# GroupNorm attention, slice attention and a top-2 expert feed-forward layer

A Trainium2 kernel in Tile, and a series of changes to it. Each change is traced through the code, then its result is given.

The kernel normalises 2304 tokens, runs four-head attention, attends over 64 slices, and sends each token to two of eight experts; `layers` runs a second time only when `bad` reports sums out of range. The `InOrder` wrappers `pe`, `dve`, `act`, `pool` and `sp` pass each wrapped instruction to `tc.keep_in_program_order`, while calls made directly on `nc` may be moved. The expert stage works through slots of 128 rows: `load` gathers token rows and copies one expert's `W1`, `turn` transposes the rows, `first` and `second` are the two matrix products, and a scatter adds the weighted result into `t_d`. Two-tile rings hold the operands, so a reused tile is ordered by its accesses in program order. The first `SURE` = 36 slots run unconditionally and the other seven of `NSL` = 43 run in nested `tc.If` blocks on the slot count `used`.

## The inputs

The reference program's inputs, by name, type and shape:

~~~text
x: float32 [1, 256, 48, 48]
L0_conv_Wq: float32 [256, 256]
L0_conv_bq: float32 [256]
L0_conv_Wk: float32 [256, 256]
L0_conv_bk: float32 [256]
L0_conv_Wv: float32 [256, 256]
L0_conv_bv: float32 [256]
L0_conv_Wo: float32 [256, 256]
L0_conv_bo: float32 [256]
L1_attn_W0: float32 [256, 256]
L1_attn_b0: float32 [256]
L1_attn_Ws: float32 [256, 64]
L1_attn_bs: float32 [64]
L1_attn_Wqkv: float32 [256, 768]
L1_attn_bqkv: float32 [768]
L1_attn_Wout: float32 [256, 256]
L1_attn_bout: float32 [256]
L1_ffn_Wg: float32 [256, 8]
L1_ffn_bg: float32 [8]
L1_ffn_W1: float32 [8, 256, 1024]
L1_ffn_b1: float32 [8, 1024]
L1_ffn_W2: float32 [8, 1024, 256]
L1_ffn_b2: float32 [8, 256]
~~~

## The kernel

This version passes the check below. Parts that the changes do not touch are left out, as marked.

~~~python
from contextlib import ExitStack
from itertools import cycle
import concourse.bass as bass
import concourse.tile as tile
from concourse import mybir
from concourse.masks import make_identity
from concourse._compat import with_exitstack
FP = mybir.dt.float32
AF = mybir.ActivationFunctionType
ALU = mybir.AluOpType
AX = mybir.AxisListType
PSUM = bass.MemoryType.PSUM
P = 128
C = 256
NT = 2304
NTT = NT // P
NH = 4
DK = 64
NF = NH * NT
TG = 256
QB = 2 * TG
NQB = NF // QB
NPAIR = NF // (2 * P)
LOW, HIGH = 1e-12, 1e20
S = 64
H1 = 8
D1 = 32
E = 8
HID = 1024
NHC = HID // P
BIG = 1.5 * 2.0**30
NSL = (2 * NT - E) // P + E
SURE = 2 * NT // P
TBLOCKS = [(t, min(512, NT - t)) for t in range(0, NT, 512)]
def bc(ap, shape):
    return ap.unsqueeze(2).to_broadcast(shape)
class InOrder:
    def __init__(self, tc, engine):
        self.tc, self.engine = tc, engine
    def __getattr__(self, name):
        def issue(*args, **kwargs):
            return self.tc.keep_in_program_order(getattr(self.engine, name)(*args, **kwargs))
        return issue
@with_exitstack
def layers(
    ctx: ExitStack,
    tc: tile.TileContext,
    bad,
    x, Wq, bq, Wk, bk, Wv, bv, Wo, bo,
    W0, b0, Ws, bs, Wqkv, bqkv, Wout, bout,
    Wg, bg, W1, b1, W2, b2,
    out,
):
    nc = tc.nc
    x_v = x[0].rearrange("(c p) h w -> p c (h w)", p=P)
    out_v = out[0].rearrange("(c p) h w -> p c (h w)", p=P)
    const = ctx.enter_context(tc.tile_pool(name="const", bufs=1))
    pe, dve, act, pool, sp = (
        InOrder(tc, e) for e in (nc.tensor, nc.vector, nc.scalar, nc.gpsimd, nc.sync)
    )
    small = ctx.enter_context(tc.tile_pool(name="small", bufs=2))
    ident = const.tile([P, P], FP, name="ident")
    make_identity(nc, ident)
    ones = const.tile([P, P], FP, name="ones")
    nc.vector.memset(ones, 1.0)
    gmat = const.tile([P, 16, 8], FP, name="gmat")
    nc.gpsimd.memset(gmat, 0.125)
    nc.gpsimd.affine_select(
        out=gmat, in_=gmat, pattern=[[-8, 16], [0, 8]], compare_op=ALU.is_ge,
        fill=0.0, base=0, channel_multiplier=1,
    )
    nc.gpsimd.affine_select(
        out=gmat, in_=gmat, pattern=[[8, 16], [0, 8]], compare_op=ALU.is_ge,
        fill=0.0, base=7, channel_multiplier=-1,
    )
    mhalf = const.tile([P, NTT], FP, name="mhalf")
    nc.vector.memset(mhalf, -0.5)
    rank = const.tile([P, NTT, E], FP, name="rank")
    nc.gpsimd.iota(
        rank, pattern=[[0, NTT], [-1, E]], base=E, channel_multiplier=0,
        allow_small_or_imprecise_dtypes=True,
    )
    not_before = const.tile([P, P], FP, name="not_before")
    nc.gpsimd.memset(not_before, -1.0)
    nc.gpsimd.affine_select(
        out=not_before, in_=not_before, pattern=[[-1, P]], compare_op=ALU.is_ge,
        fill=0.0, base=0, channel_multiplier=1,
    )
    same_e = const.tile([P, E, NTT], FP, name="same_e")
    nc.vector.memset(same_e, 1.0)
    nc.vector.memset(same_e[:, :, 0:1], 0.0)
    steps = const.tile([P, P], FP, name="steps")
# ... lines 93 to 95 left out
    dram = ctx.enter_context(tc.tile_pool(name="dram", bufs=1, space=bass.MemoryType.DRAM))
    tn_d = dram.tile([NT + P, C], FP, name="tn_d")
    t_d = dram.tile([NT + P, C], FP, name="t_d")
    empty = const.tile([P, C], FP, name="empty")
    nc.vector.memset(empty, 0.0)
    token1 = const.tile([P, NTT], FP, name="token1")
# ... lines 102 to 104 left out
    lim = const.tile([P, NSL], FP, name="lim")
    nc.vector.tensor_scalar(lim, steps[:, 0:NSL], float(P), None, ALU.mult)
    at_big = const.tile([P, NSL], FP, name="at_big")
    nc.vector.tensor_scalar(at_big, lim, BIG, None, ALU.add)
    back = const.tile([P, P], FP, name="back")
    nc.vector.tensor_scalar(back, steps, -1.0, None, ALU.mult)
    wk = const.tile([P, 2, NTT, 2], FP, name="wk")
    for k in range(2):
        nc.vector.tensor_copy(wk[:, k, :, 0], token1)
    spare = const.tile([P, 1], FP, name="spare")
# ... lines 115 to 117 left out
    stats = const.tile([P, NTT, 2], FP, name="stats")
    rstd_t = const.tile([P, NTT], FP, name="rstd_t")
    sw = const.tile([P, NTT, S], FP, name="sw")
    swT = const.tile([P, NTT // 2, P], FP, name="swT")
    ts_sum = const.tile([P, 2 * S], FP, name="ts_sum")
    sw_sum = const.tile([P, S], FP, name="sw_sum")
    t_sb = const.tile([P, NTT, C + E], FP, name="t_sb")
    t_flat = t_sb.rearrange("p i d -> p (i d)")
    layer0 = ExitStack()
    l0 = layer0.enter_context(tc.tile_pool(name="l0", bufs=1))
    x_sb = l0.tile([P, 2, NT], FP, name="x_sb")
# ... lines 129 to 133 left out
    pj = proj.enter_context(tc.tile_pool(name="proj", bufs=1))
    brow = const.tile([76, P], FP, name="brow")
    bcol = const.tile([P, 76], FP, name="bcol")
    B_Q, B_K, B_0, B_QK, B_OUT = 64, 66, 68, 70, 74
    def load_biases():
        nc.sync.dma_start(out=brow[0:64, :], in_=b1.rearrange("e (f p) -> (e f) p", p=P))
        for r, (b, n) in {64: (bq, 2), 66: (bk, 2), 68: (b0, 2), 70: (bqkv, 4), 74: (bout, 2)}.items():
            nc.sync.dma_start(
                out=brow[r : r + n, :], in_=b[0 : n * P].rearrange("(f p) -> f p", p=P)
            )
    raws = {}
    for W, name in ((Wq, "Wq"), (Wk, "Wk"), (Wv, "Wv"), (Wo, "Wo")):
        raws[name] = pj.tile([P, 2, C], FP, name=f"{name}_raw")
# ... lines 147 to 149 left out
    def load_bcast(src, n, name):
        t = const.tile([P, n], FP, name=name)
        nc.sync.dma_start(out=t, in_=src.partition_broadcast(P))
        return t
    bv_bc = load_bcast(bv, C, "bv_bc")
    bo_bc = load_bcast(bo, C, "bo_bc")
    bs_bc = load_bcast(bs, S, "bs_bc")
    bg_bc = load_bcast(bg, E, "bg_bc")
    bvrow = const.tile([1, C], FP, name="bvrow")
    nc.sync.dma_start(out=bvrow, in_=bqkv[2 * C : 3 * C].unsqueeze(0))
    def load_rows(src, n, name):
        t = const.tile([P, 2, n], FP, name=name)
        nc.sync.dma_start(out=t, in_=src.rearrange("(c p) n -> p c n", p=P))
        return t
    W0_sb = load_rows(W0, C, "W0_sb")
    Ws_sb = load_rows(Ws, S, "Ws_sb")
    Wqkv_sb = load_rows(Wqkv, 3 * C, "Wqkv_sb")
    Wg_sb = load_rows(Wg, E, "Wg_sb")
    Wout_sb = const.tile([P, 2, C + E], FP, name="Wout_sb")
    for h in range(H1):
        at = ((h // 2) % 2 * 2 + h // 4) * D1
        nc.sync.dma_start(
            out=Wout_sb[at : at + D1, h % 2, 0:C], in_=Wout[h * D1 : (h + 1) * D1, :]
        )
    bout_bc = const.tile([P, C + E], FP, name="bout_bc")
    nc.sync.dma_start(out=bout_bc[:, 0:C], in_=bout.partition_broadcast(P))
    Wl = const.tile([P, 2, S + E], FP, name="Wl")
    bl_bc = const.tile([P, S], FP, name="bl_bc")
    cs_bc = const.tile([P, E], FP, name="cs_bc")
    nc.sync.dma_start(out=tn_d[NT : NT + P, :], in_=empty)
    nc.sync.dma_start(out=t_d[NT : NT + P, :], in_=empty)
    def rsqrt(dst, var, eps, n):
        ve = small.tile([P, n], FP, name="ve", tag="ve")
        nc.vector.tensor_scalar(ve, var, eps, None, ALU.add)
        nc.gpsimd.tensor_tensor(dst, ve, mhalf[:, 0:n], ALU.pow)
    kk = l0.tile([P, 2, NT], FP, name="kk")
    q2 = l0.tile([P, NF], FP, name="q2")
    v_sb = l0.tile([P, NTT, C], FP, name="v_sb")
    WoT = l0.tile([P, 2, C], FP, name="WoT")
    with proj, tc.tile_pool(name="ps_pj", bufs=5, space=PSUM) as ps_pj, tc.tile_pool(
        name="ps_w", bufs=2, space=PSUM
    ) as ps_w:
        def transposed(dst, raw):
            pw = ps_w.tile([P, 2, C], FP, name="pw", tag="pw")
            for ci in range(2):
                for co in range(2):
                    nc.tensor.transpose(
                        pw[:, ci, co * P : (co + 1) * P], raw[:, co, ci * P : (ci + 1) * P], ident
                    )
            nc.scalar.copy(dst, pw)
            return dst
        WqT = transposed(pj.tile([P, 2, C], FP, name="WqT"), raws["Wq"])
        WkT = transposed(pj.tile([P, 2, C], FP, name="WkT"), raws["Wk"])
        st = pj.tile([P, 2, 6, 6], FP, name="st")
        mv = pj.tile([P, 2, 2], FP, name="mv")
        for c in range(2):
            for k in range(6):
                nc.vector.bn_stats(st[:, c, k, :], x_sb[:, c, k * 384 : (k + 1) * 384])
            nc.vector.bn_aggr(mv[:, c, :], st[:, c, :, :].rearrange("p a b -> p (a b)"))
        gm = gmat.rearrange("p a b -> p (a b)")
        pg = ps_w.tile([P, 512], FP, name="pw", tag="pw")
        nc.tensor.matmul(pg[:, 0:2], gm, mv[:, :, 0], start=True, stop=True)
        mean = pj.tile([P, 2], FP, name="mean")
        nc.vector.tensor_copy(mean, pg[:, 0:2])
        dm = pj.tile([P, 2], FP, name="dm")
        nc.vector.tensor_sub(dm, mv[:, :, 0], mean)
        nc.vector.tensor_mul(dm, dm, dm)
        nc.vector.tensor_add(dm, dm, mv[:, :, 1])
        pg2 = ps_w.tile([P, 512], FP, name="pw", tag="pw")
        nc.tensor.matmul(pg2[:, 0:2], gm, dm, start=True, stop=True)
        rstd = pj.tile([P, 2], FP, name="rstd")
        rsqrt(rstd, pg2[:, 0:2], 1e-5, 2)
        xn = t_flat[:, 0 : 2 * NT].rearrange("p (c n) -> p c n", c=2)
        pb = ps_w.tile([P, 512], FP, name="pw", tag="pw")
        nc.tensor.transpose(pb[:, 0:76], brow, ident[0:76, 0:76])
        nc.vector.tensor_copy(bcol, pb[:, 0:76])
        bq8 = pj.tile([P, 2], FP, name="bq8")
        nc.vector.tensor_scalar(bq8, bcol[:, B_Q : B_Q + 2], 0.125, None, ALU.mult)
        for bi, (t0, tn) in enumerate(TBLOCKS):
            toks = slice(t0, t0 + tn)
            for c in range(2):
                nc.vector.tensor_scalar(
                    xn[:, c, toks], x_sb[:, c, toks], mean[:, c : c + 1], rstd[:, c : c + 1],
                    ALU.subtract, ALU.mult,
                )
            for m in range(2):
                cols = slice(m * P, (m + 1) * P)
                pq = ps_pj.tile([P, 512], FP, name="pp", tag="pp")
                pk = ps_pj.tile([P, 512], FP, name="pp", tag="pp")
# ... lines 239 to 262 left out
            if bi == 0:
                WvT = transposed(pj.tile([P, 2, C], FP, name="WvT"), raws["Wv"])
                transposed(WoT, raws["Wo"])
        for i in range(NTT):
            pv = ps_pj.tile([P, 512], FP, name="pp", tag="pp")
# ... lines 268 to 273 left out
            if i == 0:
                W0T = transposed(pj.tile([P, 2, C], FP, name="W0T"), W0_sb)
                WoutT = transposed(pj.tile([P, 2, C], FP, name="WoutT"), Wout_sb)
        nc.vector.tensor_copy(Wl[:, :, S : S + E], Wg_sb)
        brep = pj.tile([P, 4, P], FP, name="brep")
        for k, b in enumerate((B_0, B_0 + 1, B_OUT, B_OUT + 1)):
            nc.vector.tensor_copy(brep[:, k, :], bcol[:, b : b + 1].to_broadcast([P, P]))
        pw = ps_w.tile([P, 512], FP, name="pw", tag="pw")
# ... lines 282 to 311 left out
    ends_of = const.tile([P, 2, NQB], FP, name="ends_of")
    q4 = q2.rearrange("p (h t) -> p h t", h=NH)
    side = layer0.enter_context(tc.tile_pool(name="side", bufs=1))
    OT = side.tile([P, 2, 2, TG], FP, name="OT")
    tn = side.tile([P, 6, C], FP, name="tn")
    tnT = side.tile([P, 3, 2, P], FP, name="tnT")
    def in_turn(work):
        return [w for _, w in sorted(work, key=lambda rank_work: rank_work[0])]
    def out_proj(i, ps):
# ... lines 321 to 331 left out
        def add():
            dve.tensor_tensor(t_sb[:, i, 0:C], ps[:, 0:C], bo_bc, ALU.add)
        def spread():
            s6 = small.tile([P, 6], FP, name="s6", tag="s6")
            dve.bn_stats(s6, t_sb[:, i, 0:C])
            dve.bn_aggr(stats[:, i, :], s6)
            ve = small.tile([P, 1], FP, name="ve", tag="ve")
            dve.tensor_scalar(ve, stats[:, i, 1:2], 1e-5, None, ALU.add)
            pool.tensor_tensor(rstd_t[:, i : i + 1], ve, mhalf[:, 0:1], ALU.pow)
            return ve
        def norm():
            dve.tensor_scalar(
                tn[:, i % 6, :], t_sb[:, i, 0:C], stats[:, i, 0:1], rstd_t[:, i : i + 1],
                ALU.subtract, ALU.mult,
            )
        return [(2, add), (3, spread), (7, norm)]
    def turn(i, ps):
        for c in range(2):
            pe.transpose(ps[:, C + c * P : C + (c + 1) * P], tn[:, i % 6, c * P : (c + 1) * P], ident)
        def keep():
            act.copy(tnT[:, i % 3], ps[:, C : 2 * C].rearrange("p (c t) -> p c t", c=2))
        return [(4, keep)]
    def slices(i, ps):
# ... lines 355 to 358 left out
        lg = small.tile([P, S], FP, name="lg", tag="lg")
        sm = small.tile([P, 1], FP, name="sm", tag="sm")
        nm = small.tile([P, 1], FP, name="nm", tag="nm")
        def logits():
            dve.tensor_tensor(lg, ps[:, 0:S], bl_bc, ALU.add)
            dve.tensor_reduce(nm, lg, AX.X, ALU.max, negate=True)
        def exps():
            act.activation(lg, lg, AF.Exp, bias=nm, accum_out=sm)
        def gates():
            sd = small.tile([P, 1], FP, name="sd", tag="sd")
            dve.tensor_scalar(
                sd, stats[:, i, 1:2], 1e-5, rstd_t[:, i : i + 1], ALU.add, ALU.mult
            )
            cm = small.tile([P, E], FP, name="cm", tag="cm")
            dve.tensor_scalar(cm, cs_bc, stats[:, i, 0:1], None, ALU.mult)
            dve.scalar_tensor_tensor(
                t_sb[:, i, C : C + E], ps[:, S : S + E], sd, cm, ALU.mult, ALU.add
            )
        def weights():
            dve.reciprocal(sm, sm)
            dve.tensor_scalar(sw[:, i, :], lg, sm, None, ALU.mult)
# ... lines 380 to 386 left out
        def add():
            new = ps[:, 128 : 128 + 2 * S]
            if i == 0:
                dve.tensor_copy(ts_sum, new)
                dve.tensor_copy(sw_sum, sw[:, i, :])
            else:
                dve.tensor_tensor(ts_sum, ts_sum, new, ALU.add)
                dve.tensor_tensor(sw_sum, sw_sum, sw[:, i, :], ALU.add)
        return [(10, add)]
    def attention():
        with tc.tile_pool(name="pexp", bufs=5) as pexp, tc.tile_pool(
            name="att", bufs=2
        ) as at_p, tc.tile_pool(name="ps_s", bufs=2, space=PSUM) as ps_s, tc.tile_pool(
            name="ps_av", bufs=1, space=PSUM
        ) as ps_av, tc.tile_pool(name="ps_side", bufs=1, space=PSUM) as ps_side:
            def largest(b):
                g, hp = divmod(b, 2)
                row = at_p.tile([1, QB], FP, name="row", tag="row")
                for k in range(QB // P):
                    h, t = 2 * hp + k * P // TG, g * TG + k * P % TG
                    mx = at_p.tile([P, 2 * len(TBLOCKS)], FP, name="mx", tag="mx")
                    for m in range(2):
                        for bi, (t0, n) in enumerate(TBLOCKS):
                            ps = ps_s.tile([P, 2, 512], FP, name="s", tag="s")
# ... lines 411 to 418 left out
                    nmx = at_p.tile([P, 1], FP, name="nmx", tag="nmx")
                    dve.tensor_reduce(nmx, mx, AX.X, ALU.max, negate=True)
                    pr = ps_s.tile([P, 2, 512], FP, name="s", tag="s")
# ... lines 422 to 424 left out
            def scores(b, pair, row):
                g, hp = divmod(b, 2)
                m, i = divmod(pair, NTT)
                s = ps_s.tile([P, 2, 512], FP, name="s", tag="s")
# ... lines 429 to 443 left out
                p = pexp.tile([P, 2, 512], FP, name="p", tag="p")
                act.activation(p, s, AF.Exp)
                return p
            def sums(pair, p, st):
                if pair == 0:
                    st["first"] = p
                elif pair == 1:
                    st["acc"] = at_p.tile([P, 2, 512], FP, name="acc", tag="acc")
                    dve.tensor_add(st["acc"], st["first"], p)
                else:
                    dve.tensor_add(st["acc"], st["acc"], p)
            def times_values(pair, p, st):
                m, i = divmod(pair, NTT)
                if pair == 0:
                    st["av"] = ps_av.tile([P, 2, QB], FP, name="av", tag="av")
                for c in range(2):
                    h = 2 * m + c
                    for r in range(2):
                        rows = slice(r * DK, (r + 1) * DK)
                        pe.matmul(
                            st["av"][c * DK : (c + 1) * DK, r, :], v_sb[rows, i, h * DK : (h + 1) * DK],
                            p[rows, c, :], start=(pair == 0), stop=(pair == NPAIR - 1),
                        )
            def close(st):
                both = st["both"] = at_p.tile([P, QB], FP, name="both", tag="both")
                dve.tensor_add(both, st["acc"][:, 0, :], st["acc"][:, 1, :])
                up = at_p.tile([P, QB], FP, name="up", tag="up")
                dve.tensor_reduce(up, st["av"].rearrange("p r q -> p q r"), AX.X, ALU.add)
                o = st["o"] = at_p.tile([P, TG], FP, name="o", tag="o")
                low = at_p.tile([DK, QB], FP, name="low", tag="low")
                def lower():
                    act.copy(low, up[DK:P, :])
                def halves():
                    for j in range(2):
                        qs = slice(j * TG, (j + 1) * TG)
                        dve.tensor_add(o[j * DK : (j + 1) * DK, :], up[0:DK, qs], low[:, qs])
                return [lower, halves]
            def follow(k):
                pa = ps_side.tile([P, 512], FP, name="pa", tag="pa")
                pb = ps_side.tile([P, 512], FP, name="pb", tag="pb")
                work = []
                for lag, (step, ps) in enumerate(
                    ((out_proj, pa), (turn, pa), (slices, pb), (gather, pb))
                ):
                    if 0 <= k - 2 - lag < NTT - 2:
                        work.extend(step(k - 2 - lag, ps))
                return work, pb
            def between(b, st):
# ... lines 492 to 497 left out
                rinv = at_p.tile([P, TG], FP, name="rinv", tag="rinv")
                def invert():
                    dve.reciprocal(rinv, pb[:, 256:512])
                def divide():
                    dve.tensor_mul(OT[:, (b // 2) % 2, b % 2, :], st["o"], rinv)
                def extremes():
                    dve.tensor_reduce(ends_of[:, 0, b : b + 1], st["both"], AX.X, ALU.max)
                    dve.tensor_reduce(ends_of[:, 1, b : b + 1], pb[:, 256:512], AX.X, ALU.min)
# ... lines 506 to 530 left out
                    def before(pair=pair, p=p, st=st):
                        times_values(pair, p, st)
# ... lines 533 to 544 left out
    ps_den = sums_done.enter_context(tc.tile_pool(name="ps_den", bufs=1, space=PSUM))
    ps_o = tail.enter_context(tc.tile_pool(name="ps_o", bufs=6, space=PSUM))
    den = ps_den.tile([P, S], FP, name="den")
    pts = ps_den.tile([P, 2 * S], FP, name="pts")
    def weights_transposed(j0, n):
        pt = ps_o.tile([P, 512], FP, name="pt", tag="pm")
        for k in range(n):
            pe.transpose(
                pt[:, k * P : (k + 1) * P],
                sw[:, 2 * (j0 + k) : 2 * (j0 + k) + 2, :].rearrange("p a s -> p (a s)"), ident,
            )
        act.copy(swT[:, j0 : j0 + n, :], pt[:, 0 : n * P].rearrange("p (k t) -> p k t", k=n))
    for k, step in enumerate((out_proj, turn, slices)):
        work = []
        for i in range(NTT - 2, NTT):
            work.extend(step(i, ps_o.tile([P, 512], FP, name="pm", tag="pm")))
# ... lines 561 to 563 left out
        if k == 2:
            pe.matmul(den, ones, sw_sum, start=True, stop=False)
        for w in in_turn(work):
            w()
# ... lines 568 to 578 left out
    wts = ctx.enter_context(tc.tile_pool(name="wts", bufs=1))
    w2_sb = wts.tile([P, E, NHC, C], FP, name="w2_sb")
    for e in range(E):
        nc.sync.dma_start(out=w2_sb[:, e], in_=W2[e].rearrange("(f p) d -> p f d", p=P))
    b2_bc = wts.tile([P, E * C], FP, name="b2_bc")
    nc.sync.dma_start(out=b2_bc, in_=b2.rearrange("e d -> (e d)").partition_broadcast(P))
    fp = ctx.enter_context(tc.tile_pool(name="ffn", bufs=1))
    route = ctx.enter_context(tc.tile_pool(name="route", bufs=1))
    gating = ExitStack()
    gp = gating.enter_context(tc.tile_pool(name="gate", bufs=1))
    with tc.tile_pool(name="sa", bufs=1) as sa:
        tw = sa.tile([P, C + E], FP, name="tw")
        with sums_done, tc.tile_pool(name="ps_b", bufs=4, space=PSUM) as ps_b, tc.tile_pool(
            name="ps_sc", bufs=1, space=PSUM
        ) as ps_sc:
            dve.tensor_tensor(ts_sum, ts_sum, pts, ALU.add)
            ph = ps_b.tile([P, 2, S], FP, name="ph", tag="mm")
            for m in range(2):
                for c in range(2):
                    pe.matmul(
                        ph[:, m, :], W0_sb[:, c, m * P : (m + 1) * P], ts_sum[:, c * S : (c + 1) * S],
                        start=(c == 0), stop=(c == 1),
                    )
            rd = sa.tile([P, S], FP, name="rd")
            dve.tensor_scalar(rd, den, 1e-9, None, ALU.add)
            dve.reciprocal(rd, rd)
            dr = sa.tile([P, S], FP, name="dr")
            dve.tensor_mul(dr, den, rd)
            def times_dr(b, n):
                t = sa.tile([P, n, S], FP, name=f"dr{b}")
                dve.tensor_tensor(
                    t, bc(bcol[:, b : b + n], [P, n, S]), dr.unsqueeze(1).to_broadcast([P, n, S]),
                    ALU.mult,
                )
                return t
            b0dr = times_dr(B_0, 2)
            hsT = sa.tile([P, 2, S], FP, name="hsT")
            dve.tensor_tensor(hsT, ph, rd.unsqueeze(1).to_broadcast([P, 2, S]), ALU.mult)
            dve.tensor_tensor(hsT, hsT, b0dr, ALU.add)
            qk = sa.tile([P, 2, 2, S], FP, name="qk")
            phs = []
            for u in range(2):
                ph = ps_b.tile([P, 2, S], FP, name="ph", tag="mm")
# ... lines 622 to 632 left out
            psc = ps_sc.tile([P, 2, 512], FP, name="psc")
# ... lines 634 to 641 left out
            vs = sa.tile([S, C], FP, name="vs")
            pv = ps_b.tile([S, C], FP, name="pv", tag="mm")
# ... lines 644 to 650 left out
            am = sa.tile([P, 2, 2], FP, name="am")
            dve.tensor_reduce(am, sc, AX.X, ALU.max)
            a = sa.tile(by_head, FP, name="a")
# ... lines 654 to 656 left out
            aT = sa.tile([S, 2, 2, P], FP, name="aT")
            for v in range(2):
                pa = ps_b.tile([S, 2, P], FP, name="pa", tag="mm")
# ... lines 660 to 667 left out
            pk = ps_b.tile([P, 4, D1], FP, name="pk", tag="mm")
# ... lines 669 to 676 left out
            tok_sb = sa.tile([P, 4, D1], FP, name="tok_sb")
# ... lines 678 to 680 left out
            pt = ps_b.tile([P, 2, S], FP, name="pt2", tag="mm")
# ... lines 682 to 684 left out
            tokT = sa.tile([P, 2, 2, S], FP, name="tokT")
            dve.tensor_copy(tokT, pt.unsqueeze(2).to_broadcast([P, 2, 2, S]))
            pw = ps_b.tile([P, C + E], FP, name="pw", tag="mm")
# ... lines 688 to 693 left out
        def normed(i0):
            tn2 = norm.tile([P, 6, C], FP, name="tn2", tag="tn2")
            for i in range(i0, i0 + 6):
                act.activation(
                    tn2[:, i - i0, :], t_sb[:, i, 0:C], AF.Identity,
                    bias=shift[:, i : i + 1], scale=rstd_t[:, i : i + 1],
                )
            nc.sync.dma_start(
                out=tn_d[i0 * P : (i0 + 6) * P, :].rearrange("(i p) c -> p i c", p=P), in_=tn2
            )
        shift = const.tile([P, NTT], FP, name="shift")
        with tc.tile_pool(name="ps_y0", bufs=8, space=PSUM) as ps_y0, tc.tile_pool(
            name="norm", bufs=2
        ) as norm:
            for i0 in range(0, NTT, 6):
                pys = [ps_y0.tile([P, C + E], FP, name="py", tag="py") for _ in range(6)]
                for k, py in enumerate(pys):
                    j, u = divmod(i0 + k, 2)
                    rows = slice(u * S, (u + 1) * S)
                    pe.matmul(py, swT[rows, j, :], tw[rows, :], start=True, stop=(u == 0))
                for k in range(1, 6, 2):
                    pe.matmul(pys[k], ident, t_sb[:, i0 + k, :], start=False, stop=True)
                for k, py in enumerate(pys):
                    i = i0 + k
                    s6 = small.tile([P, 6], FP, name="s6", tag="s6")
                    if k % 2 == 0:
                        dve.tensor_tensor(t_sb[:, i, :], t_sb[:, i, :], py, ALU.add)
                        dve.bn_stats(s6, t_sb[:, i, 0:C])
                    else:
                        dve.bn_stats(s6, py[:, 0:C])
                        act.copy(t_sb[:, i, :], py)
                    dve.bn_aggr(stats[:, i, :], s6)
                these = slice(i0, i0 + 6)
                ve = small.tile([P, 6], FP, name="ve6", tag="ve6")
                dve.tensor_scalar(ve, stats[:, these, 1], 1e-5, None, ALU.add)
                pool.tensor_tensor(rstd_t[:, these], ve, mhalf[:, 0:6], ALU.pow)
                pool.tensor_tensor(shift[:, these], stats[:, these, 0], rstd_t[:, these], ALU.mult)
                pool.tensor_scalar(shift[:, these], shift[:, these], -1.0, None, ALU.mult)
                nc.sync.dma_start(
                    out=t_d[i0 * P : (i0 + 6) * P, :].rearrange("(i p) c -> p i c", p=P),
                    in_=t_sb[:, these, 0:C],
# ... lines 735 to 738 left out
    used_i = route.tile([1, 1], mybir.dt.int32, name="used_i")
    expert_i = route.tile([1, NSL], mybir.dt.int32, name="expert_i")
    slot_w = route.tile([P, NSL], FP, name="slot_w")
    slot_t = route.tile([P, NSL], mybir.dt.int32, name="slot_t")
    b1_e = bcol[:, 0 : E * NHC].rearrange("p (e f) -> p e f", e=E)
    b2_e = b2_bc.rearrange("p (e d) -> p e d", e=E)
    with gating, tc.tile_pool(name="onehot", bufs=1) as oh, tc.tile_pool(
        name="ps_lg", bufs=1, space=PSUM
    ) as ps_lg:
        full = [P, NTT, E]
        lg = gp.tile(full, FP, name="lg")
# ... lines 750 to 755 left out
        sel = gp.tile([P, 2, NTT, E], FP, name="sel")
        def first_max(v, n):
            m = gp.tile([P, NTT], FP, name=f"m{n}")
            dve.tensor_reduce(m, v, AX.X, ALU.max)
            key = gp.tile(full, FP, name=f"key{n}")
            dve.tensor_tensor(key, v, bc(m, full), ALU.is_equal)
            dve.tensor_mul(key, key, rank)
            km = gp.tile([P, NTT], FP, name=f"km{n}")
            dve.tensor_reduce(km, key, AX.X, ALU.max)
            dve.tensor_tensor(sel[:, n], key, bc(km, full), ALU.is_equal)
            return m
        m1 = first_max(lg, 0)
        lg2 = gp.tile(full, FP, name="lg2")
        dve.scalar_tensor_tensor(lg2, sel[:, 0], -3.0e38, lg, ALU.mult, ALU.add)
        m2 = first_max(lg2, 1)
        both = gp.tile([P, E, NTT], FP, name="both")
        dve.tensor_tensor(both.rearrange("p e i -> p i e"), sel[:, 0], sel[:, 1], ALU.add)
        bothf = both.rearrange("p e i -> p (e i)")
        pto = ps_lg.tile([P, E * NTT], FP, name="pto")
        pe.matmul(pto, ones, bothf, start=True, stop=True)
        pin = ps_lg.tile([P, E, NTT], FP, name="pin")
        pe.matmul(pin.rearrange("p e i -> p (e i)"), not_before, bothf, start=True, stop=True)
        e2 = gp.tile([P, NTT], FP, name="e2")
        dve.tensor_sub(e2, m2, m1)
        act.activation(e2, e2, AF.Exp)
        act.activation(gp.tile([P, 1], FP, name="table"), e2[:, 0:1], AF.Gelu)
        upto = gp.tile([P, E, NTT], FP, name="upto")
# ... lines 783 to 786 left out
        over = gp.tile([P, E, NTT], FP, name="over")
# ... lines 788 to 791 left out
        ntl = gp.tile([P, E], FP, name="ntl")
        dve.tensor_reduce(ntl, over, AX.X, ALU.add)
        pos = gp.tile([P, E, NTT], FP, name="pos")
        dve.tensor_tensor(pos, upto, pin, ALU.add)
        ends = gp.tile([P, E], FP, name="ends")
        dve.tensor_tensor_scan(ends, ones[:, 0:E], ntl, 0.0, ALU.mult, ALU.add)
        w1st = gp.tile([P, NTT], FP, name="w1st")
        dve.tensor_scalar(w1st, e2, 1.0, None, ALU.add)
        base = gp.tile([P, E], FP, name="base")
# ... lines 801 to 807 left out
        K = 2 * NTT
        slot = gp.tile([P, 2, NTT], FP, name="slot")
        dve.tensor_reduce(slot, sel, AX.X, ALU.add)
        slot = slot.rearrange("p k i -> p (k i)")
        first_slot = gp.tile([P, K], FP, name="first_slot")
        dve.tensor_scalar(first_slot, slot, 0.5 - P // 2, BIG, ALU.add, ALU.add)
        row = gp.tile([P, K], FP, name="row")
        dve.scalar_tensor_tensor(row, first_slot, -BIG, slot, ALU.add, ALU.subtract)
        in_tile = oh.tile([P, K, NSL], FP, name="in_tile")
        what = oh.tile([P, K, 2, NSL], FP, name="what")
        in_row = t_flat[:, 0 : K * P].rearrange("p (k r) -> p k r", r=P)
        pw = ps_lg.tile([P, 2, NSL], FP, name="pw")
        G = 9
        wkf = wk.rearrange("p k i w -> p (k i) w")
        def find_tile(k, n):
            ks = slice(k, k + n)
            dve.tensor_tensor(
                in_tile[:, ks, :], bc(first_slot[:, ks], [P, n, NSL]),
                at_big.unsqueeze(1).to_broadcast([P, n, NSL]), ALU.is_equal,
            )
        for k in range(0, K, G):
            ks = slice(k, k + G)
            if k % NTT == 0:
                find_tile(k, NTT)
            pool.tensor_tensor(
                what[:, ks], in_tile[:, ks, :].unsqueeze(2).to_broadcast([P, G, 2, NSL]),
                wkf[:, ks, :].unsqueeze(3).to_broadcast([P, G, 2, NSL]), ALU.mult,
            )
            dve.tensor_tensor(
# ... lines 837 to 844 left out
        past = gp.tile([P, NSL, E], FP, name="past")
        dve.tensor_tensor(
            past, bc(steps[:, 0:NSL], [P, NSL, E]), ends.unsqueeze(1).to_broadcast([P, NSL, E]), ALU.is_ge
        )
        ex = gp.tile([P, NSL], FP, name="ex")
        dve.tensor_reduce(ex, past, AX.X, ALU.add)
        dve.tensor_scalar(expert_i, ex[0:1, :], float(E - 1), None, ALU.min)
        dve.tensor_scalar(used_i, ends[0:1, E - 1 : E], float(NSL), None, ALU.min)
        empties = gp.tile([P, NSL], FP, name="empties")
        dve.tensor_scalar(empties, pw[:, 0, :], 0.0, spare, ALU.is_equal, ALU.mult)
        dve.scalar_tensor_tensor(empties, pw[:, 0, :], -1.0, empties, ALU.add, ALU.add)
        dve.tensor_scalar(slot_t, empties, 0.0, float(NT + P - 1), ALU.max, ALU.min)
        dve.tensor_copy(slot_w, pw[:, 1, :])
    def expert_of(s, engine):
        return nc.values_load(
            expert_i[:, s : s + 1], engines=(engine,), min_val=0, max_val=E - 1,
            skip_runtime_bounds_check_because="it is counted from 0 and cut at E - 1",
        )
    with tc.tile_pool(name="ps_h", bufs=1, space=PSUM) as ps_h, tc.tile_pool(
        name="ps_y", bufs=1, space=PSUM
    ) as ps_y, tc.tile_pool(name="ps_t", bufs=1, space=PSUM) as ps_t, tc.tile_pool(
        name="ps_j", bufs=1, space=PSUM
    ) as ps_j:
        def ring(pool, n, shape, name):
            return cycle([pool.tile(shape, FP, name=f"{name}{k}") for k in range(n)])
        ring_xs, ring_w1 = ring(fp, 2, [P, C], "xs"), ring(fp, 2, [P, 2, HID], "w1")
        ring_xT, ring_hid = ring(fp, 2, [P, 2, P], "xT"), ring(fp, 2, [P, NHC, P], "hid")
        ring_y = ring(fp, 2, [P, C], "y")
        ring_ph, ring_py = ring(ps_h, 3, [P, 4, P], "ph"), ring(ps_y, 2, [P, C], "py")
        ring_pt = ring(ps_t, 2, [P, 2, P], "pt")
        def load(s):
            xs = next(ring_xs)
            nc.gpsimd.indirect_dma_start(
                out=xs, out_offset=None, in_=tn_d[:, :],
                in_offset=bass.IndirectOffsetOnAxis(ap=slot_t[:, s : s + 1], axis=0),
                bounds_check=NT + P - 1, oob_is_err=True,
            )
            w1 = next(ring_w1)
            e = expert_of(s, mybir.EngineType.SP)
            nc.sync.dma_start(
                out=w1, in_=W1[bass.ds(e, 1)].rearrange("e (c p) f -> p (e c) f", p=P)
            )
            return xs, w1
        def turn(xs):
            pt = next(ring_pt)
            for c in range(2):
                pe.transpose(pt[:, c, :], xs[:, c * P : (c + 1) * P], ident)
            xT = next(ring_xT)
            dve.tensor_copy(xT, pt)
            return xT
        def first(s, xT, w1):
            e = expert_of(s, mybir.EngineType.Activation)
            hid = next(ring_hid)
            for f0 in range(0, NHC, 4):
                ph = next(ring_ph)
                for f in range(f0, f0 + 4):
                    for c in range(2):
                        pe.matmul(
                            ph[:, f - f0, :], w1[:, c, f * P : (f + 1) * P], xT[:, c, :],
                            start=(c == 0), stop=(c == 1),
                        )
                for f in range(f0, f0 + 4):
                    act.activation(
                        hid[:, f, :], ph[:, f - f0, :], AF.Gelu, bias=b1_e[:, bass.ds(e, 1), f],
                    )
            return hid
        def second(s, hid, meanwhile):
            e = expert_of(s, mybir.EngineType.PE)
            py = next(ring_py)
            for f in range(NHC):
                pe.matmul(
                    py, hid[:, f, :],
                    w2_sb[:, bass.ds(e, 1), f, :].rearrange("p e d -> p (e d)"),
                    start=(f == 0), stop=(f == NHC - 1),
                )
                if f == 2:
                    meanwhile()
            e = expert_of(s, mybir.EngineType.DVE)
            y = next(ring_y)
            dve.tensor_tensor(
                y, py, b2_e[:, bass.ds(e, 1), :].rearrange("p e d -> p (e d)"), ALU.add
            )
            dve.tensor_scalar(y, y, slot_w[:, s : s + 1], None, ALU.mult)
            nc.gpsimd.indirect_dma_start(
                out=t_d[:, :], out_offset=bass.IndirectOffsetOnAxis(ap=slot_t[:, s : s + 1], axis=0),
                in_=y, in_offset=None, bounds_check=NT + P - 1, oob_is_err=True,
                compute_op=ALU.add,
            )
        loaded = {s: load(s) for s in range(2)}
        turned, hid = {}, {}
        def turn_next(s):
            if s < NSL:
                xs, w1 = loaded.pop(s)
                turned[s] = turn(xs), w1
        def judge():
            both = fp.tile([P, 2], FP, name="both", tag="judge")
            for k, op in enumerate((ALU.max, ALU.min)):
                dve.tensor_reduce(both[:, k : k + 1], ends_of[:, k, :], AX.X, op)
            dve.tensor_scalar(both[:, 0:1], both[:, 0:1], HIGH, None, ALU.is_gt)
            dve.tensor_scalar(both[:, 1:2], both[:, 1:2], LOW, None, ALU.is_lt)
            dve.tensor_tensor(both[:, 0:1], both[:, 0:1], both[:, 1:2], ALU.max)
            pm = ps_j.tile([1, P], FP, name="pm")
            pe.transpose(pm, both[:, 0:1], ident)
            dve.tensor_reduce(bad, pm, AX.X, ALU.max)
        turn_next(0)
        for s in range(SURE):
            hid[s] = first(s, *turned.pop(s))
            if s + 2 <= SURE:
                loaded[s + 2] = load(s + 2)
            if s == 0:
                turn_next(1)
            else:
                second(s - 1, hid.pop(s - 1), lambda: turn_next(s + 1))
            if s == 4 and bad is not None:
                judge()
        second(SURE - 1, hid.pop(SURE - 1), lambda: None)
        used = nc.values_load(
            used_i, min_val=0, max_val=NSL,
            skip_runtime_bounds_check_because="it is a sum of counts, cut at NSL",
        )
        with ExitStack() as more:
            for s in range(SURE, NSL):
                more.enter_context(tc.If(used > s))
                if s + 1 < NSL:
                    loaded[s + 1] = load(s + 1)
                second(s, first(s, *turned.pop(s)), lambda: turn_next(s + 1))
    with tc.tile_pool(name="fin", bufs=len(TBLOCKS)) as fin, tc.tile_pool(
        name="ps_f", bufs=4, space=PSUM
    ) as ps_f:
        tts = []
        for t0, n in TBLOCKS:
            tt = fin.tile([P, 4, C], FP, name="tt", tag="tt")
            tts.append(tt)
            sp.dma_start(
                out=tt[:, 0 : n // P, :], in_=t_d[t0 : t0 + n, :].rearrange("(i p) c -> p i c", p=P)
            )
        for (t0, n), tt in zip(TBLOCKS, tts):
            ob = fin.tile([P, 2, 512], FP, name="ob", tag="ob")
            for c in range(2):
                pt = ps_f.tile([P, 512], FP, name="pt", tag="pt")
                for k in range(n // P):
                    nc.tensor.transpose(
                        pt[:, k * P : (k + 1) * P], tt[:, k, c * P : (c + 1) * P], ident
                    )
                if c == 0:
                    nc.vector.tensor_copy(ob[:, c, 0:n], pt[:, 0:n])
                else:
                    nc.scalar.copy(ob[:, c, 0:n], pt[:, 0:n])
            sp.dma_start(out=out_v[:, :, t0 : t0 + n], in_=ob[:, :, 0:n])
@with_exitstack
def kernel_body(ctx: ExitStack, tc: tile.TileContext, *args):
    verdict = ctx.enter_context(tc.tile_pool(name="verdict", bufs=1))
    bad = verdict.tile([1, 1], mybir.dt.int32, name="bad")
    layers(tc, bad, *args)
    again = tc.nc.values_load(
        bad, min_val=0, max_val=1, skip_runtime_bounds_check_because="it is the result of a comparison"
    )
    with tc.If(again > 0):
        layers(tc, None, *args)
_INS = [
    "x",
# ... lines 1006 to 1011 left out
_OUTS = [((1, 256, 48, 48), "float32")]
def kernel(**inputs):
    import numpy as _np
    import concourse.bacc as _bacc
    import concourse.tile as _tile
    from concourse import mybir as _mybir
    from concourse.bass_utils import run_bass_kernel_spmd as _run
    nc = _bacc.Bacc("TRN2", target_bir_lowering=False, num_devices=1)
    arrays, args = {}, []
    for name in _INS:
        a = _np.ascontiguousarray(inputs[name])
        arrays[f"in_{name}_dram"] = a
        args.append(nc.dram_tensor(f"in_{name}_dram", a.shape, _mybir.dt.from_np(a.dtype), kind="ExternalInput").ap())
    for i, (shape, dtype) in enumerate(_OUTS):
        dt = _mybir.dt.from_np(_np.dtype(dtype))
        args.append(nc.dram_tensor(f"out_{i}_dram", shape, dt, kind="ExternalOutput").ap())
# ... lines 1028 to 1033 left out
~~~

## The check

Each version is built for the chip and then run in the instruction-level simulator with its race detector on. The run must end, and the outputs must be finite and agree with the reference within bounds. A version can fail by a data race (a PSUM bank conflict among them), a semaphore race, a deadlock, NaN or inf, wrong values, a read of memory that it has not written, or a refusal by the build. The simulator fills memory that was never written with NaN and refuses most reads of bytes that still belong to an earlier tile. Tile gives a tile its slot at its first write; tiles of one tag take their slots in the order in which the code first writes them, while other ready work may be reordered; a deadlock over slots is found when the kernel is built.

## Change 1, to the kernel above

~~~diff
--- before.py
+++ after.py
@@ -879,7 +879,7 @@
                 in_offset=bass.IndirectOffsetOnAxis(ap=slot_t[:, s : s + 1], axis=0),
                 bounds_check=NT + P - 1, oob_is_err=True,
             )
-            w1 = next(ring_w1)
+            w1 = fp.tile([P, 2, HID], FP, name="w1", tag="w1")
             e = expert_of(s, mybir.EngineType.SP)
             nc.sync.dma_start(
                 out=w1, in_=W1[bass.ds(e, 1)].rearrange("e (c p) f -> p (e c) f", p=P)
~~~

The change takes `w1` in `load` from a tag of the one-buffer pool `fp` instead of from the two-tile `ring_w1`. Two things are to be checked: whether `load(1)` can wait for the `w1` slot without holding up `first(0)`, and whether each `load(s + 1)` inside the nested `tc.If` blocks can get the slot that the `w1` of `first(s)` occupies.

`load(0)` takes the one `w1` slot and `load(1)` asks for it. The slot is freed by the 16 matmuls of `first(0)`, which need the `w1` of `load(0)`, the `xT` of `turn_next(0)` and `ring_ph` tiles. None of these waits for `load(1)`, and its copy goes through `nc.sync`, outside the held orders. The first place holds, and the turn repeats until `load(36)`, written at `s = 34`, gets the slot after `first(35)`.

`load(36)` is thus written outside every block, while its reader `first(36)` is written inside `tc.If(used > s)` with `s = 36`. A block is scheduled as a discrete unit and a tile's release follows all its accessors, so this slot comes back only behind the whole block.

Inside the block `loaded[s + 1] = load(s + 1)` is `load(37)`, whose `out=w1` copy needs the slot. One slot, one holder: the copy waits for the release, the release waits for the end of the block, and the block cannot end without the copy. The circle is closed when the schedule is built.

Verdict: it deadlocks.

Result: the version deadlocked.

~~~text
DeadlockException: Deadlock detected!
Tile w1_11808 (needed by I-11812, InstDMACopy from kernel.py::884) is waiting for a slot of tag 'w1' (without tag= or offset=, a tile's tag is its name) of pool 'ffn' (bufs=1); all of that tag's slots are held by w1_11702.
If the tiles on a line above must be live at the same time, raise bufs= for their tag or give some of them another tag.
  line 1028, in kernel: with _tile.TileContext(nc) as tc:
~~~

## Change 2, to the kernel above

~~~diff
--- before.py
+++ after.py
@@ -920,7 +920,7 @@
                 if f == 2:
                     meanwhile()
             e = expert_of(s, mybir.EngineType.DVE)
-            y = next(ring_y)
+            y = fp.tile([P, C], FP, name="y", tag="y")
             dve.tensor_tensor(
                 y, py, b2_e[:, bass.ds(e, 1), :].rearrange("p e d -> p (e d)"), ALU.add
             )
~~~

The change takes `y` in `second` from a tag of the one-buffer pool `fp` instead of from the two-tile `ring_y`. Two things are to be checked: whether the slot of `y` is released by each scatter before the next in-order `dve` write needs it, and whether that release also reaches the `second` calls inside the nested `tc.If` blocks.

Each `second` writes `y` twice on `dve`, the bias add and the multiply by `slot_w`, and the scatter then reads it. With one slot the next add waits for that scatter to complete. The scatter needs `y`, `slot_t`, which is filled before the expert loop, and earlier accesses to `t_d`; both `dve` writes of its `y` stand ahead of the next add. The gathers that share `nc.gpsimd` wait for transposes of `turn` that read the same `ring_xs` tile, and not for a `y` slot. Every wait for `y` therefore points to work written earlier, and the slot changes hands once per call.

The `y` of `second(SURE - 1, ...)` is written and scattered before the first `tc.If`, so its release precedes that block. In a block `s`, `y` is first written, multiplied and scattered before the block for `s + 1` is entered. All its accessors lie in one block, the release falls there too, and the nested block finds the slot free. The names `y0` and `y1` of `ring_y` are other tags and are never written.

Verdict: it passes the check.

Result: the version passed the check.

## Change 3, on top of change 2

~~~diff
--- before.py
+++ after.py
@@ -1,5 +1,4 @@
 from contextlib import ExitStack
-from itertools import cycle
 import concourse.bass as bass
 import concourse.tile as tile
 from concourse import mybir
@@ -582,7 +581,7 @@
         nc.sync.dma_start(out=w2_sb[:, e], in_=W2[e].rearrange("(f p) d -> p f d", p=P))
     b2_bc = wts.tile([P, E * C], FP, name="b2_bc")
     nc.sync.dma_start(out=b2_bc, in_=b2.rearrange("e d -> (e d)").partition_broadcast(P))
-    fp = ctx.enter_context(tc.tile_pool(name="ffn", bufs=1))
+    fp = ctx.enter_context(tc.tile_pool(name="ffn", bufs=2))
     route = ctx.enter_context(tc.tile_pool(name="route", bufs=1))
     gating = ExitStack()
     gp = gating.enter_context(tc.tile_pool(name="gate", bufs=1))
@@ -860,43 +859,36 @@
             expert_i[:, s : s + 1], engines=(engine,), min_val=0, max_val=E - 1,
             skip_runtime_bounds_check_because="it is counted from 0 and cut at E - 1",
         )
-    with tc.tile_pool(name="ps_h", bufs=1, space=PSUM) as ps_h, tc.tile_pool(
-        name="ps_y", bufs=1, space=PSUM
-    ) as ps_y, tc.tile_pool(name="ps_t", bufs=1, space=PSUM) as ps_t, tc.tile_pool(
+    with tc.tile_pool(name="ps_h", bufs=3, space=PSUM) as ps_h, tc.tile_pool(
+        name="ps_y", bufs=2, space=PSUM
+    ) as ps_y, tc.tile_pool(name="ps_t", bufs=2, space=PSUM) as ps_t, tc.tile_pool(
         name="ps_j", bufs=1, space=PSUM
     ) as ps_j:
-        def ring(pool, n, shape, name):
-            return cycle([pool.tile(shape, FP, name=f"{name}{k}") for k in range(n)])
-        ring_xs, ring_w1 = ring(fp, 2, [P, C], "xs"), ring(fp, 2, [P, 2, HID], "w1")
-        ring_xT, ring_hid = ring(fp, 2, [P, 2, P], "xT"), ring(fp, 2, [P, NHC, P], "hid")
-        ring_y = ring(fp, 2, [P, C], "y")
-        ring_ph, ring_py = ring(ps_h, 3, [P, 4, P], "ph"), ring(ps_y, 2, [P, C], "py")
-        ring_pt = ring(ps_t, 2, [P, 2, P], "pt")
         def load(s):
-            xs = next(ring_xs)
+            xs = fp.tile([P, C], FP, name="xs", tag="xs")
             nc.gpsimd.indirect_dma_start(
                 out=xs, out_offset=None, in_=tn_d[:, :],
                 in_offset=bass.IndirectOffsetOnAxis(ap=slot_t[:, s : s + 1], axis=0),
                 bounds_check=NT + P - 1, oob_is_err=True,
             )
-            w1 = next(ring_w1)
+            w1 = fp.tile([P, 2, HID], FP, name="w1", tag="w1")
             e = expert_of(s, mybir.EngineType.SP)
             nc.sync.dma_start(
                 out=w1, in_=W1[bass.ds(e, 1)].rearrange("e (c p) f -> p (e c) f", p=P)
             )
             return xs, w1
         def turn(xs):
-            pt = next(ring_pt)
+            pt = ps_t.tile([P, 2, P], FP, name="pt", tag="pt")
             for c in range(2):
                 pe.transpose(pt[:, c, :], xs[:, c * P : (c + 1) * P], ident)
-            xT = next(ring_xT)
+            xT = fp.tile([P, 2, P], FP, name="xT", tag="xT")
             dve.tensor_copy(xT, pt)
             return xT
         def first(s, xT, w1):
             e = expert_of(s, mybir.EngineType.Activation)
-            hid = next(ring_hid)
+            hid = fp.tile([P, NHC, P], FP, name="hid", tag="hid")
             for f0 in range(0, NHC, 4):
-                ph = next(ring_ph)
+                ph = ps_h.tile([P, 4, P], FP, name="ph", tag="ph")
                 for f in range(f0, f0 + 4):
                     for c in range(2):
                         pe.matmul(
@@ -910,7 +902,7 @@
             return hid
         def second(s, hid, meanwhile):
             e = expert_of(s, mybir.EngineType.PE)
-            py = next(ring_py)
+            py = ps_y.tile([P, C], FP, name="py", tag="py")
             for f in range(NHC):
                 pe.matmul(
                     py, hid[:, f, :],
@@ -948,9 +940,9 @@
             dve.tensor_reduce(bad, pm, AX.X, ALU.max)
         turn_next(0)
         for s in range(SURE):
-            hid[s] = first(s, *turned.pop(s))
             if s + 2 <= SURE:
                 loaded[s + 2] = load(s + 2)
+            hid[s] = first(s, *turned.pop(s))
             if s == 0:
                 turn_next(1)
             else:
~~~

The change replaces the remaining rings with tagged tiles, gives `fp` and the PSUM pools matching buffer counts, and moves `load(s + 2)` ahead of `first(s)`. Two things are to be checked: whether `load(s + 2)` can wait for a `w1` slot that the later-written `first(s)` frees, and whether tiles used across the nested `tc.If` blocks free their slots in time for later loads.

`load(0)` and `load(1)` take both `w1` slots. `load(2)` is written ahead of `first(0)`, and its copy waits for the 16 matmuls of `first(0)` that read the first tile. Those need that `w1`, `xT` and `ph` tiles, none of which waits for `load(2)`, and the copy on `nc.sync` is not held in order. So `first(s)` passes the waiting copy for every `s` to 34.

`load(36)` is written outside the blocks, but its reader `first(36)` is inside `tc.If(used > s)` with `s = 36`. A release follows all accessors and a block is one unit, so this slot returns only after that outer block. In it `load(37)` takes the second slot; its reader `first(37)` is in the nested block for 37, so that slot returns only after the nested block.

The nested block also writes `load(38)`, a third `w1`. Two slots, two holders: one waits for the nested block, the other for the outer block that contains it, and the nested block waits for a slot. `xT` crosses the blocks in the same way, but `load(38)` is written before `turn_next(38)`, so `w1` is met first.

Verdict: it deadlocks.

Result: the version deadlocked.

~~~text
DeadlockException: Deadlock detected!
Tile w1_12149 (needed by I-12144, BassTileConditionalBlock from kernel.py::957) is waiting for a slot of tag 'w1' (without tag= or offset=, a tile's tag is its name) of pool 'ffn' (bufs=2); all of that tag's slots are held by w1_11933, w1_12083.
If the tiles on a line above must be live at the same time, raise bufs= for their tag or give some of them another tag.
  line 1020, in kernel: with _tile.TileContext(nc) as tc:
~~~

## Change 4, to the kernel above

~~~diff
--- before.py
+++ after.py
@@ -947,38 +947,25 @@
             pe.transpose(pm, both[:, 0:1], ident)
             dve.tensor_reduce(bad, pm, AX.X, ALU.max)
         turn_next(0)
-        for s in range(SURE):
+        for s in range(NSL):
+            if s + 2 < NSL:
+                loaded[s + 2] = load(s + 2)
             hid[s] = first(s, *turned.pop(s))
-            if s + 2 <= SURE:
-                loaded[s + 2] = load(s + 2)
             if s == 0:
                 turn_next(1)
             else:
                 second(s - 1, hid.pop(s - 1), lambda: turn_next(s + 1))
             if s == 4 and bad is not None:
                 judge()
-        second(SURE - 1, hid.pop(SURE - 1), lambda: None)
-        used = nc.values_load(
-            used_i, min_val=0, max_val=NSL,
-            skip_runtime_bounds_check_because="it is a sum of counts, cut at NSL",
-        )
-        with ExitStack() as more:
-            for s in range(SURE, NSL):
-                more.enter_context(tc.If(used > s))
-                if s + 1 < NSL:
-                    loaded[s + 1] = load(s + 1)
-                second(s, first(s, *turned.pop(s)), lambda: turn_next(s + 1))
-    with tc.tile_pool(name="fin", bufs=len(TBLOCKS)) as fin, tc.tile_pool(
+        second(NSL - 1, hid.pop(NSL - 1), lambda: None)
+    with tc.tile_pool(name="fin", bufs=3) as fin, tc.tile_pool(
         name="ps_f", bufs=4, space=PSUM
     ) as ps_f:
-        tts = []
         for t0, n in TBLOCKS:
             tt = fin.tile([P, 4, C], FP, name="tt", tag="tt")
-            tts.append(tt)
-            sp.dma_start(
+            nc.sync.dma_start(
                 out=tt[:, 0 : n // P, :], in_=t_d[t0 : t0 + n, :].rearrange("(i p) c -> p i c", p=P)
             )
-        for (t0, n), tt in zip(TBLOCKS, tts):
             ob = fin.tile([P, 2, 512], FP, name="ob", tag="ob")
             for c in range(2):
                 pt = ps_f.tile([P, 512], FP, name="pt", tag="pt")
@@ -990,7 +977,7 @@
                     nc.vector.tensor_copy(ob[:, c, 0:n], pt[:, 0:n])
                 else:
                     nc.scalar.copy(ob[:, c, 0:n], pt[:, 0:n])
-            sp.dma_start(out=out_v[:, :, t0 : t0 + n], in_=ob[:, :, 0:n])
+            nc.sync.dma_start(out=out_v[:, :, t0 : t0 + n], in_=ob[:, :, 0:n])
 @with_exitstack
 def kernel_body(ctx: ExitStack, tc: tile.TileContext, *args):
     verdict = ctx.enter_context(tc.tile_pool(name="verdict", bufs=1))
~~~

The change runs all `NSL` slots in one unconditional loop with `load(s + 2)` ahead of `first(s)`, and issues the final DMAs through `nc.sync` with three buffers in `fin`. Two things are to be checked: whether `first(s)` still reads its own expert's weights from its `ring_w1` tile, and whether slots past the used count leave the real rows of `t_d` unchanged.

`ring_w1` cycles through two tiles, and `load(0)` and `load(1)` take one each. At `s = 0` the loop now calls `load(2)`, whose `next(ring_w1)` returns the first tile again, and only afterwards is `first(0)` written, with that same tile in `turned[0]`. Accesses to one tile are ordered as the program writes them: `load(0)` writes, `load(2)` writes, `first(0)` reads. The 16 matmuls therefore read `W1` of the expert of slot 2.

This holds for every `s` up to 40, since `s + 2 < NSL` with `NSL` = 43. Where slots `s` and `s + 2` share an expert the data agree; where another expert follows, the last two slots of an expert use foreign weights, while `b1_e` and `w2_sb` still follow `s`. `ring_xs` escapes, because `turn(s)` is written before `load(s + 2)`.

Slots past the used count are harmless: `expert_i` is cut at 7, and `slot_t` and `slot_w` treat their rows as they treat the empty rows of a partly filled slot. The misread weights alone reach real rows of `t_d`, finite and properly ordered, but wrong.

Verdict: it gives wrong values.

Result: the version gave wrong values.

~~~text
output 0 (1, 256, 48, 48): relative error 6.119e-02 (under 2e-2 is asked for); farthest at (0, 108, 44, 47): -0.3959479033946991 for 0.13483671844005585
~~~

## Change 5, on top of change 2

~~~diff
--- before.py
+++ after.py
@@ -1,5 +1,4 @@
 from contextlib import ExitStack
-from itertools import cycle
 import concourse.bass as bass
 import concourse.tile as tile
 from concourse import mybir
@@ -30,7 +29,6 @@
 NHC = HID // P
 BIG = 1.5 * 2.0**30
 NSL = (2 * NT - E) // P + E
-SURE = 2 * NT // P
 TBLOCKS = [(t, min(512, NT - t)) for t in range(0, NT, 512)]
 def bc(ap, shape):
     return ap.unsqueeze(2).to_broadcast(shape)
@@ -55,9 +53,7 @@
     x_v = x[0].rearrange("(c p) h w -> p c (h w)", p=P)
     out_v = out[0].rearrange("(c p) h w -> p c (h w)", p=P)
     const = ctx.enter_context(tc.tile_pool(name="const", bufs=1))
-    pe, dve, act, pool, sp = (
-        InOrder(tc, e) for e in (nc.tensor, nc.vector, nc.scalar, nc.gpsimd, nc.sync)
-    )
+    pe, dve, act, pool = (InOrder(tc, e) for e in (nc.tensor, nc.vector, nc.scalar, nc.gpsimd))
     small = ctx.enter_context(tc.tile_pool(name="small", bufs=2))
     ident = const.tile([P, P], FP, name="ident")
     make_identity(nc, ident)
@@ -849,7 +845,6 @@
         ex = gp.tile([P, NSL], FP, name="ex")
         dve.tensor_reduce(ex, past, AX.X, ALU.add)
         dve.tensor_scalar(expert_i, ex[0:1, :], float(E - 1), None, ALU.min)
-        dve.tensor_scalar(used_i, ends[0:1, E - 1 : E], float(NSL), None, ALU.min)
         empties = gp.tile([P, NSL], FP, name="empties")
         dve.tensor_scalar(empties, pw[:, 0, :], 0.0, spare, ALU.is_equal, ALU.mult)
         dve.scalar_tensor_tensor(empties, pw[:, 0, :], -1.0, empties, ALU.add, ALU.add)
@@ -860,43 +855,36 @@
             expert_i[:, s : s + 1], engines=(engine,), min_val=0, max_val=E - 1,
             skip_runtime_bounds_check_because="it is counted from 0 and cut at E - 1",
         )
-    with tc.tile_pool(name="ps_h", bufs=1, space=PSUM) as ps_h, tc.tile_pool(
-        name="ps_y", bufs=1, space=PSUM
-    ) as ps_y, tc.tile_pool(name="ps_t", bufs=1, space=PSUM) as ps_t, tc.tile_pool(
+    with tc.tile_pool(name="ps_h", bufs=3, space=PSUM) as ps_h, tc.tile_pool(
+        name="ps_y", bufs=2, space=PSUM
+    ) as ps_y, tc.tile_pool(name="ps_t", bufs=2, space=PSUM) as ps_t, tc.tile_pool(
         name="ps_j", bufs=1, space=PSUM
     ) as ps_j:
-        def ring(pool, n, shape, name):
-            return cycle([pool.tile(shape, FP, name=f"{name}{k}") for k in range(n)])
-        ring_xs, ring_w1 = ring(fp, 2, [P, C], "xs"), ring(fp, 2, [P, 2, HID], "w1")
-        ring_xT, ring_hid = ring(fp, 2, [P, 2, P], "xT"), ring(fp, 2, [P, NHC, P], "hid")
-        ring_y = ring(fp, 2, [P, C], "y")
-        ring_ph, ring_py = ring(ps_h, 3, [P, 4, P], "ph"), ring(ps_y, 2, [P, C], "py")
-        ring_pt = ring(ps_t, 2, [P, 2, P], "pt")
         def load(s):
-            xs = next(ring_xs)
+            xs = fp.tile([P, C], FP, name="xs", tag="xs")
             nc.gpsimd.indirect_dma_start(
                 out=xs, out_offset=None, in_=tn_d[:, :],
                 in_offset=bass.IndirectOffsetOnAxis(ap=slot_t[:, s : s + 1], axis=0),
                 bounds_check=NT + P - 1, oob_is_err=True,
             )
-            w1 = next(ring_w1)
+            w1 = fp.tile([P, 2, HID], FP, name="w1", tag="w1")
             e = expert_of(s, mybir.EngineType.SP)
             nc.sync.dma_start(
                 out=w1, in_=W1[bass.ds(e, 1)].rearrange("e (c p) f -> p (e c) f", p=P)
             )
             return xs, w1
         def turn(xs):
-            pt = next(ring_pt)
+            pt = ps_t.tile([P, 2, P], FP, name="pt", tag="pt")
             for c in range(2):
                 pe.transpose(pt[:, c, :], xs[:, c * P : (c + 1) * P], ident)
-            xT = next(ring_xT)
+            xT = fp.tile([P, 2, P], FP, name="xT", tag="xT")
             dve.tensor_copy(xT, pt)
             return xT
         def first(s, xT, w1):
             e = expert_of(s, mybir.EngineType.Activation)
-            hid = next(ring_hid)
+            hid = fp.tile([P, NHC, P], FP, name="hid", tag="hid")
             for f0 in range(0, NHC, 4):
-                ph = next(ring_ph)
+                ph = ps_h.tile([P, 4, P], FP, name="ph", tag="ph")
                 for f in range(f0, f0 + 4):
                     for c in range(2):
                         pe.matmul(
@@ -910,7 +898,7 @@
             return hid
         def second(s, hid, meanwhile):
             e = expert_of(s, mybir.EngineType.PE)
-            py = next(ring_py)
+            py = ps_y.tile([P, C], FP, name="py", tag="py")
             for f in range(NHC):
                 pe.matmul(
                     py, hid[:, f, :],
@@ -947,38 +935,25 @@
             pe.transpose(pm, both[:, 0:1], ident)
             dve.tensor_reduce(bad, pm, AX.X, ALU.max)
         turn_next(0)
-        for s in range(SURE):
+        for s in range(NSL):
+            if s + 2 < NSL:
+                loaded[s + 2] = load(s + 2)
             hid[s] = first(s, *turned.pop(s))
-            if s + 2 <= SURE:
-                loaded[s + 2] = load(s + 2)
             if s == 0:
                 turn_next(1)
             else:
                 second(s - 1, hid.pop(s - 1), lambda: turn_next(s + 1))
             if s == 4 and bad is not None:
                 judge()
-        second(SURE - 1, hid.pop(SURE - 1), lambda: None)
-        used = nc.values_load(
-            used_i, min_val=0, max_val=NSL,
-            skip_runtime_bounds_check_because="it is a sum of counts, cut at NSL",
-        )
-        with ExitStack() as more:
-            for s in range(SURE, NSL):
-                more.enter_context(tc.If(used > s))
-                if s + 1 < NSL:
-                    loaded[s + 1] = load(s + 1)
-                second(s, first(s, *turned.pop(s)), lambda: turn_next(s + 1))
-    with tc.tile_pool(name="fin", bufs=len(TBLOCKS)) as fin, tc.tile_pool(
+        second(NSL - 1, hid.pop(NSL - 1), lambda: None)
+    with tc.tile_pool(name="fin", bufs=3) as fin, tc.tile_pool(
         name="ps_f", bufs=4, space=PSUM
     ) as ps_f:
-        tts = []
         for t0, n in TBLOCKS:
             tt = fin.tile([P, 4, C], FP, name="tt", tag="tt")
-            tts.append(tt)
-            sp.dma_start(
+            nc.sync.dma_start(
                 out=tt[:, 0 : n // P, :], in_=t_d[t0 : t0 + n, :].rearrange("(i p) c -> p i c", p=P)
             )
-        for (t0, n), tt in zip(TBLOCKS, tts):
             ob = fin.tile([P, 2, 512], FP, name="ob", tag="ob")
             for c in range(2):
                 pt = ps_f.tile([P, 512], FP, name="pt", tag="pt")
@@ -990,7 +965,7 @@
                     nc.vector.tensor_copy(ob[:, c, 0:n], pt[:, 0:n])
                 else:
                     nc.scalar.copy(ob[:, c, 0:n], pt[:, 0:n])
-            sp.dma_start(out=out_v[:, :, t0 : t0 + n], in_=ob[:, :, 0:n])
+            nc.sync.dma_start(out=out_v[:, :, t0 : t0 + n], in_=ob[:, :, 0:n])
 @with_exitstack
 def kernel_body(ctx: ExitStack, tc: tile.TileContext, *args):
     verdict = ctx.enter_context(tc.tile_pool(name="verdict", bufs=1))
~~~

The change replaces the remaining rings with tagged tiles, keeps `fp` at one buffer, runs all `NSL` slots unconditionally with `load(s + 2)` before `first(s)`, and reworks the final DMAs. Two things are to be checked: whether `first(s)` can finish its `pe` matmuls while `hid` of `s - 1` holds the only slot, and whether unused slots leave the real rows of `t_d` unchanged.

`first(s)` issues 16 matmuls into two `ph` tiles, and eight activations then write `hid`. The `hid` of `s - 1` is freed by the eight matmuls of `second(s - 1)`, which are written behind those 16. But the 16 touch `w1`, `xT` and `ph`, never `hid`. `ps_h` has three slots, and the activations of `s - 1` that drain the earlier `ph` tiles need only `first(s - 1)` and `second(s - 2)`, both already ahead on `pe`. So `pe` passes `first(s)`, runs `second(s - 1)`, and the activations get the slot. The one `xT` slot is freed by the same 16 matmuls, written before `turn(s + 1)` copies into it. `load(s + 2)` waits aside on `nc.sync` and `nc.gpsimd` for `first(s + 1)` and `turn(s + 1)`, which use the tiles of `load(s + 1)`. PSUM takes 3 + 2 + 2 + 1 = 8 banks.

For a slot past the used count no `first_slot` equals its `at_big`, so its `what` columns are zero. `slot_t` and `slot_w` are computed elementwise over all 43 columns, so its rows get what empty rows of a partly filled slot get: a zero weight and an index cut to 0..2431, all written rows of `tn_d`. `expert_i` is cut at 7, and the scatter adds zero.

Verdict: it passes the check.

Result: the version passed the check.

## Change 6, on top of change 5

~~~diff
--- before.py
+++ after.py
@@ -29,6 +29,7 @@
 NHC = HID // P
 BIG = 1.5 * 2.0**30
 NSL = (2 * NT - E) // P + E
+SURE = 2 * NT // P
 TBLOCKS = [(t, min(512, NT - t)) for t in range(0, NT, 512)]
 def bc(ap, shape):
     return ap.unsqueeze(2).to_broadcast(shape)
@@ -53,7 +54,9 @@
     x_v = x[0].rearrange("(c p) h w -> p c (h w)", p=P)
     out_v = out[0].rearrange("(c p) h w -> p c (h w)", p=P)
     const = ctx.enter_context(tc.tile_pool(name="const", bufs=1))
-    pe, dve, act, pool = (InOrder(tc, e) for e in (nc.tensor, nc.vector, nc.scalar, nc.gpsimd))
+    pe, dve, act, pool, sp = (
+        InOrder(tc, e) for e in (nc.tensor, nc.vector, nc.scalar, nc.gpsimd, nc.sync)
+    )
     small = ctx.enter_context(tc.tile_pool(name="small", bufs=2))
     ident = const.tile([P, P], FP, name="ident")
     make_identity(nc, ident)
@@ -578,7 +581,7 @@
         nc.sync.dma_start(out=w2_sb[:, e], in_=W2[e].rearrange("(f p) d -> p f d", p=P))
     b2_bc = wts.tile([P, E * C], FP, name="b2_bc")
     nc.sync.dma_start(out=b2_bc, in_=b2.rearrange("e d -> (e d)").partition_broadcast(P))
-    fp = ctx.enter_context(tc.tile_pool(name="ffn", bufs=1))
+    fp = ctx.enter_context(tc.tile_pool(name="ffn", bufs=2))
     route = ctx.enter_context(tc.tile_pool(name="route", bufs=1))
     gating = ExitStack()
     gp = gating.enter_context(tc.tile_pool(name="gate", bufs=1))
@@ -732,7 +735,6 @@
                 if i0 > 0:
                     normed(i0 - 6)
             normed(NTT - 6)
-    used_i = route.tile([1, 1], mybir.dt.int32, name="used_i")
     expert_i = route.tile([1, NSL], mybir.dt.int32, name="expert_i")
     slot_w = route.tile([P, NSL], FP, name="slot_w")
     slot_t = route.tile([P, NSL], mybir.dt.int32, name="slot_t")
~~~

The change raises the `ffn` pool from one buffer to two, removes the `used_i` tile, and defines `SURE` and `sp` again. Two things are to be checked: whether the doubled tiles of `fp` fit in SBUF beside the other open pools, and whether each `load(s + 2)`, written before `first(s)`, can wait for its `w1` slot without blocking the work that frees it.

Per partition the tags of `fp` take `xs` 1 KiB, `w1` 8, `xT` 1, `hid` 4 and `y` 1, together 15 KiB; two buffers take 30 KiB, and the `judge` tile is 8 bytes each. The kernel printed above keeps the same 30 KiB in this pool as five two-tile rings, with the same pools open beside it. Among the large printed neighbours are `w2_sb` 64 KiB, `b2_bc` 8, `t_sb` 18.6 and the `onehot` tiles 18.1, 138.7 KiB with `fp`, against the ≈208 KiB usable by the Trainium skill's SBUF page. It fits.

`load(0)` and `load(1)` take both `w1` slots, and the copy of `load(s + 2)` waits for the 16 matmuls of `first(s)`. Those need the `w1` of `load(s)`, the `xT` of `turn(s)` and `ph` tiles, none of which waits for `load(s + 2)`; the copy on `nc.sync` is outside the held orders, so `first(s)` runs past it. The loop has no `tc.If`, so each release comes right behind its readers. `used_i` has no remaining writer or reader, and `SURE` and `sp` are used nowhere.

Verdict: it passes the check.

Result: the version passed the check.
